# Conditioned bidirectional selective state-space block with folded projections, in float32

A Trainium2 kernel in raw Bass, and a series of changes to it. Each change is traced through the code, then its result is given.

The kernel runs in two blocks, `setup_kernel` and `ssm_kernel`, which pass weights, parameters and tokens through DRAM scratch. In `setup_kernel` the tensor engine folds 16 weight tiles (`NF`) through alternating PSUM banks and computes the conditioning products in `modulate`. The scalar engine copies banks out, GPSIMD supplies reciprocal roots and skip rows, and the vector engine normalises eight token chunks two at a time into `xn2`, whose first part has held `wada` until then. In `ssm_kernel` the engines walk the same sequence of units over batches, segments and channel tiles, with softplus, decay, scan and gating spread over the engines. Within a block, the order between engines and DMAs is written by hand as semaphore increments and counted waits.

## The inputs

The reference program's inputs, by name, type and shape:

~~~text
x: float32 [4, 1024, 512]
cond_2048: float32 [4, 1024]
cond_1024: float32 [4, 512]
L0_cond_norm1_g: float32 [512]
L0_cond_norm1_b: float32 [512]
L0_cond_norm2_g: float32 [512]
L0_cond_norm2_b: float32 [512]
L0_cond_Wx: float32 [1024, 512]
L0_cond_bx: float32 [1024]
L0_cond_Wz: float32 [1024, 512]
L0_cond_bz: float32 [1024]
L0_cond_Wf: float32 [512, 1024]
L0_cond_bf: float32 [512]
L0_cond_Wada: float32 [1536, 1024]
L0_cond_bada: float32 [1536]
L0_cond_Wc1: float32 [1024, 1024]
L0_cond_bc1: float32 [1024]
L0_cond_Wc2: float32 [1024, 1024]
L0_cond_bc2: float32 [1024]
L0_cond_Wdbc1: float32 [96, 1024]
L0_cond_Wdt1: float32 [1024, 64]
L0_cond_bdt1: float32 [1024]
L0_cond_Alog1: float32 [1024, 16]
L0_cond_Dp1: float32 [1024]
L0_cond_Wdbc2: float32 [96, 1024]
L0_cond_Wdt2: float32 [1024, 64]
L0_cond_bdt2: float32 [1024]
L0_cond_Alog2: float32 [1024, 16]
L0_cond_Dp2: float32 [1024]
~~~

## The kernel

This version passes the check below. Parts that the changes do not touch are left out, as marked.

~~~python
import concourse.bass as bass
from concourse import mybir
from contextlib import ExitStack
fp32 = mybir.dt.float32
ALU = mybir.AluOpType
ACT = mybir.ActivationFunctionType
B, S, D, E, N, R = 4, 1024, 512, 1024, 16, 64
P = 128
TC = 512
NC = B * S // TC
DT = D // P
ET = E // P
KE = E // P
TB = TC // P
NG = 4
GR = N // NG
RD = R + 2 * N
SEGS = 4
HALF = [0, 1, 1, 0]
UPB = SEGS * ET
LOW = -40.0
EPS = 1e-5
PA, PBZ, PBD, PDP, PBX, NP_ = 0, N, N + 1, N + 2, N + 3, N + 4
class Count:
    def __init__(self, b, i, per_b, per_i, c):
        self.b, self.i, self.per_b, self.per_i, self.c = b, i, per_b, per_i, c
    def __add__(self, o):
        if isinstance(o, int):
            return Count(self.b, self.i, self.per_b, self.per_i, self.c + o)
        return Count(self.b, self.i, self.per_b + o.per_b, self.per_i + o.per_i, self.c + o.c)
    def __sub__(self, o):
        return self + o * -1
    def __mul__(self, k):
        return Count(self.b, self.i, self.per_b * k, self.per_i * k, self.c * k)
    __rmul__ = __mul__
    def value(self):
        assert self.c >= 0 and self.per_b >= 0 and self.per_i >= 0
        v = self.c
        if self.per_i:
            v = self.i * self.per_i + v
        if self.per_b:
            v = self.b * self.per_b + v
        return v
def value(x):
    return x if isinstance(x, int) else x.value()
def setup_kernel(nc, t, scratch):
    with ExitStack() as ctx:
        def sb(name, shape):
            return ctx.enter_context(nc.sbuf_tensor(name, shape, fp32))
        def sem(name):
            return ctx.enter_context(nc.semaphore(name))
        gate = t["gate"]
        ident = t["ident"]
        xn2 = sb("xn2", [P, NC * TB, D])
        wada = xn2[:, 0:24, :].rearrange("p a d -> p (a d)").rearrange("p (k m) -> p k m", k=KE)
        wz = sb("wz", [P, KE, D])
        gs = sb("gs", [P, B, 2, D])
        wct = sb("wct", [P, 2, KE, P])
        wcz = sb("wcz", [P, 2, D])
        wczt = sb("wczt", [P, 2, D])
        xin = sb("xin", [P, 2, TB, D])
        xsk = sb("xsk", [P, TB, D])
        wdbc = sb("wdbc", [P, 2, KE, RD])
        wproj = sb("wproj", [P, 2, DT, RD])
        dbo = sb("dbo", [RD, 2, TC])
        bfb = sb("bfb", [P, D])
        par = sb("par", [P, 2, ET, NP_])
        rows = sb("rows", [B, 6, D])
        ct = sb("ct", [P, KE * B])
        cc = sb("cc", [P, KE * B])
        cols = sb("cols", [P, 3, DT])
        bz = sb("bz", [P, KE])
        dbias = sb("dbias", [RD, 2])
        st = sb("st", [P, TB, 6])
        mv = sb("mv", [P, TB, 2])
        ve = sb("ve", [P, TB])
        rs = sb("rs", [P, TB])
        mhalf = sb("mhalf", [P, TB])
        pad = sb("pad", [P, 1])
        gain = sb("gain", [P, D])
        shift = sb("shift", [P, D])
        ps = [ctx.enter_context(nc.psum_tensor(f"ps{i}", [P, TC], fp32)) for i in range(8)]
        c_in, wada_in, rows_in, fold_in, cols_in = (sem(n) for n in
                                                    ("c_in", "wada_in", "rows_in", "fold_in", "cols_in"))
        wz_in = sem("wz_in")
        wct_in = [sem(f"wct_in{j}") for j in range(2)]
        id_ready, gs_out, gs_in, par_out = (sem(n) for n in ("id_ready", "gs_out", "gs_in", "par_out"))
        cc_step, silu_ready, ada_mm, row_step, par_ready = (sem(n) for n in (
            "cc_step", "silu_ready", "ada_mm", "row_step", "par_ready"))
        gate_ready, fold_mm, wcz_ready, bcz_ready, wczt_mm, wczt_ready = (sem(n) for n in (
            "gate_ready", "fold_mm", "wcz_ready", "bcz_ready", "wczt_mm", "wczt_ready"))
        proj_ready, bias_ready, bias_mm = (sem(n) for n in ("proj_ready", "bias_ready", "bias_mm"))
        wcz_out = [sem(f"wcz_out{j}") for j in range(2)]
        x_in = [sem(f"x_in{j}") for j in range(2)]
        stats_step, ve_ready, rs_ready, gain_ready, n1_ready, x1_ready, xsk_ready, n2_ready, xsk_out = (
            sem(n) for n in ("stats_step", "ve_ready", "rs_ready", "gain_ready", "n1_ready", "x1_ready",
                             "xsk_ready", "n2_ready", "xsk_out"))
        xnt_mm, xnt_ready, dbc_mm, dbo_ready = (sem(n) for n in (
            "xnt_mm", "xnt_ready", "dbc_mm", "dbo_ready"))
        xnt_out = sem("xnt_out")
        dbo_out = [sem(f"dbo_out{j}") for j in range(2)]
        block = ctx.enter_context(nc.Block())
        def xn_tile(c, d):
            return xn2[:, TB * c:TB * (c + 1), d * P:(d + 1) * P]
        NF = 2 * ET
        FA = 4
        FX = NF + 1 - NC
        @block.sync
        def _(sp):
            sp.dma_start(ct[:], t["cT"]).then_inc(c_in, 16)
            def load_small():
                for n, (src, m) in enumerate((("g1", 0), ("b1", 0), ("bada", 0), ("bada", 1))):
                    sp.dma_start(rows[:, n, :], t[src][m * D:(m + 1) * D].partition_broadcast(B)).then_inc(rows_in, 16)
                sp.dma_start(bz[:], t["bz"]).then_inc(fold_in, 16)
                sp.dma_start(wdbc[:], t["wdbcT"]).then_inc(fold_in, 16)
                sp.dma_start(par[:], t["par"]).then_inc(fold_in, 16)
                for n, name in enumerate(("g2", "b2", "bgate")):
                    sp.dma_start(cols[:, n, :], t[name]).then_inc(cols_in, 16)
                sp.dma_start(bfb[:], t["bf"].partition_broadcast(P)).then_inc(cols_in, 16)
            def gain_round_trip():
                sp.wait_ge(row_step, 4)
                sp.dma_start(scratch["gs"], rows[:, 4:6, :]).then_inc(gs_out, 16)
                sp.wait_ge(gs_out, 16)
                sp.dma_start(gs[:].rearrange("p b m d -> p (b m d)"),
                             scratch["gs"].rearrange("b m d -> (b m d)").partition_broadcast(P)).then_inc(gs_in, 16)
            def store_tokens(c):
                sp.wait_ge(xnt_ready, DT * (c + 1))
                for d in range(DT):
                    sp.dma_start(scratch["xn"][c, :, d, :].rearrange("p (j t) -> p j t", j=TB),
                                 xn_tile(c, d)).then_inc(xnt_out, 16)
            for f in range(NF):
                if f >= 2:
                    sp.wait_ge(bias_mm, f - 1)
                sp.dma_start(wct[:, f % 2], t["wcT"][f]).then_inc(wct_in[f % 2], 16)
                if f == 1:
                    load_small()
                if f in (1, 2):
                    half = slice((f - 1) * KE // 2, f * KE // 2)
                    sp.dma_start(wada[:, half, :], t["wadaT"][:, half, :]).then_inc(wada_in, 16)
                if f == FA + 1:
                    gain_round_trip()
                if f >= FX + 1:
                    store_tokens(f - FX - 1)
                if f >= 3:
                    g = f - 3
                    sp.wait_ge(wczt_ready, g + 1)
                    sp.dma_start(scratch["wz"][g], wczt[:, g % 2, :]).then_inc(wcz_out[g % 2], 16)
            for c in range(NF - FX - 1, NC):
                store_tokens(c)
            for g in range(NF - 3, NF):
                sp.wait_ge(wczt_ready, g + 1)
                sp.dma_start(scratch["wz"][g], wczt[:, g % 2, :]).then_inc(wcz_out[g % 2], 16)
            sp.wait_ge(par_ready, 2)
            sp.wait_ge(bcz_ready, NF)
            sp.dma_start(scratch["par"].rearrange("f p n -> p f n"),
                         par[:].rearrange("p a e n -> p (a e) n")).then_inc(par_out, 16)
            for c in range(NC):
                for d in range(2):
                    sp.wait_ge(dbo_ready, 2 * c + d + 1)
                    sp.dma_start(scratch["dl"][d, c], dbo[0:R, d, :]).then_inc(dbo_out[d], 16)
                    sp.dma_start(scratch["bc"][d, c], dbo[R:RD, d, :]).then_inc(dbo_out[d], 16)
            sp.wait_ge(par_out, 16)
            for j in range(2):
                sp.wait_ge(wcz_out[j], 16 * NF // 2)
                sp.wait_ge(dbo_out[j], 32 * NC)
            sp.wait_ge(xnt_out, 16 * DT * NC)
        @block.gpsimd
        def _(pool):
            nc.gpsimd.memset(mhalf[:], -0.5)
            nc.gpsimd.memset(ident[:], 0.0).then_inc(id_ready, 1)
            pool.wait_ge(id_ready, 1)
            nc.gpsimd.affine_select(out=ident[:], in_=ident[:], compare_op=ALU.not_equal, fill=1.0, base=0,
                                    pattern=[[-1, P]], channel_multiplier=1).then_inc(id_ready, 1)
            pool.wait_ge(wada_in, 32)
            for k in range(2):
                pool.dma_start(xin[:, k], t["x"][k]).then_inc(x_in[k], 16)
            pool.wait_ge(gs_in, 16)
            pool.wait_ge(cols_in, 64)
            with pool.Fori(0, NC // 2) as b:
                for k in range(2):
                    c = 2 * b + k
                    for half in range(2):
                        pool.wait_ge(ve_ready, 2 * c + half + 1)
                        nc.gpsimd.tensor_tensor(rs[:], ve[:], mhalf[:], ALU.pow).then_inc(rs_ready, 1)
                    pool.wait_ge(x1_ready, TB * c + TB)
                    pool.wait_ge(xsk_out, 16 * c)
                    for j in range(TB):
                        last = nc.gpsimd.tensor_tensor(xsk[:, j, :], xin[:, k, j, :], bfb[:], ALU.add)
                    last.then_inc(xsk_ready, 1)
                    pool.wait_ge(xsk_ready, c + 1)
                    pool.dma_start(scratch["xs"][c], xsk[:]).then_inc(xsk_out, 16)
                    pool.wait_ge(n2_ready, TB * (c + 1))
                    pool.dma_start(xin[:, k], t["x"][c + 2]).then_inc(x_in[k], 16)
            for k in range(2):
                pool.wait_ge(x_in[k], 16 * (NC // 2 + 1))
            pool.wait_ge(xsk_out, 16 * NC)
        @block.scalar
        def _(act):
            act.dma_start(wz[:], t["Wz"]).then_inc(wz_in, 16)
            nc.scalar.preload_act_table_set("natural_log_exp_and_others")
            act.wait_ge(cc_step, 1)
            nc.scalar.activation(cc[:], cc[:], ACT.Exp, scale=-1.0).then_inc(cc_step, 1)
            act.wait_ge(cc_step, 2)
            nc.scalar.activation(cc[:], cc[:], ACT.Ln, bias=1.0).then_inc(cc_step, 1)
            act.wait_ge(cc_step, 3)
            nc.scalar.activation(cc[:], cc[:], ACT.Exp, scale=-1.0).then_inc(cc_step, 1)
            act.wait_ge(fold_in, 48)
            nc.scalar.activation(par[:, :, :, PA:PA + N].rearrange("p a e n -> p (a e) n"),
                                 par[:, :, :, PA:PA + N].rearrange("p a e n -> p (a e) n"),
                                 ACT.Exp).then_inc(par_ready, 1)
            act.wait_ge(cols_in, 64)
            def transposed_tokens(c):
                for d in range(DT):
                    act.wait_ge(xnt_mm, DT * c + d + 1)
                    nc.scalar.activation(xn_tile(c, d), ps[7][:].rearrange("p (j t) -> p j t", j=TB), ACT.Identity,
                                         scale=cols[:, 0, d:d + 1], bias=cols[:, 1, d:d + 1]).then_inc(xnt_ready, 1)
            for f in range(NF + 1):
                if f >= FX:
                    transposed_tokens(f - FX)
                if f < NF:
                    act.wait_ge(fold_mm, f + 1)
                    if f >= 2:
                        act.wait_ge(wczt_mm, f - 1)
                    nc.scalar.activation(wcz[:, f % 2, :], ps[f % 2][:], ACT.Copy).then_inc(wcz_ready, 1)
                    act.wait_ge(bias_mm, f + 1)
                    bcz = par[:, f // ET, f % ET, PBZ:PBZ + 1]
                    nc.scalar.activation(bcz, ps[4][:, f:f + 1], ACT.Identity, bias=bcz).then_inc(bcz_ready, 1)
                if f >= 1:
                    act.wait_ge(wczt_mm, f)
                    if f >= 3:
                        act.wait_ge(wcz_out[(f - 1) % 2], 16 * ((f - 1) // 2))
                    nc.scalar.activation(wczt[:, (f - 1) % 2, :], ps[2 + (f - 1) % 2][:], ACT.Copy).then_inc(wczt_ready, 1)
        @block.vector
        def _(dve):
            dve.wait_ge(c_in, 16)
            nc.vector.tensor_scalar(cc[:], ct[:], LOW, None, ALU.max).then_inc(cc_step, 1)
            dve.wait_ge(cc_step, 4)
            nc.vector.tensor_tensor(ct[:], ct[:], cc[:], ALU.mult).then_inc(silu_ready, 1)
            dve.wait_ge(par_ready, 1)
            nc.vector.tensor_scalar(par[:, :, :, PA:PA + N].rearrange("p a e n -> p (a e) n"),
                                    par[:, :, :, PA:PA + N].rearrange("p a e n -> p (a e) n"),
                                    -1.0, None, ALU.mult).then_inc(par_ready, 1)
            dve.wait_ge(ada_mm, 3)
            dve.wait_ge(rows_in, 64)
            nc.vector.scalar_tensor_tensor(out=rows[:, 3, :], in0=ps[7][0:B, :], scalar=1.0, in1=rows[:, 3, :],
                                           op0=ALU.add, op1=ALU.add).then_inc(row_step, 1)
            nc.vector.tensor_tensor(rows[:, 2, :], ps[6][0:B, :], rows[:, 2, :], ALU.add).then_inc(row_step, 1)
            dve.wait_ge(row_step, 2)
            nc.vector.tensor_tensor(rows[:, 4, :], rows[:, 0, :], rows[:, 3, :], ALU.mult)
            nc.vector.tensor_tensor(rows[:, 1, :], rows[:, 1, :], rows[:, 3, :], ALU.mult).then_inc(row_step, 1)
            dve.wait_ge(row_step, 3)
            nc.vector.tensor_tensor(rows[:, 5, :], rows[:, 1, :], rows[:, 2, :], ALU.add).then_inc(row_step, 1)
            dve.wait_ge(cols_in, 64)
            for d in range(DT):
                nc.vector.tensor_scalar(gate[:, :, d], ps[4][:, NF + d * B:NF + (d + 1) * B], cols[:, 2, d:d + 1], None,
                                        ALU.add).then_inc(gate_ready, 1)
            dve.wait_ge(gs_in, 16)
            def normalise(c, b, k):
                for half in range(2):
                    for j in range(TB):
                        if half == 0 and j == 0:
                            dve.wait_ge(x_in[k], 16 * (b + 1))
                        if half == 1:
                            dve.wait_ge(x1_ready, TB * c + j + 1)
                        nc.vector.bn_stats(st[:, j, :], xin[:, k, j, :]).then_inc(stats_step, 1)
                    dve.wait_ge(stats_step, 16 * c + 8 * half + TB)
                    nc.vector.memset(pad[:], 0.0)
                    for j in range(TB):
                        nc.vector.bn_aggr(mv[:, j, :], st[:, j, :]).then_inc(stats_step, 1)
                    dve.wait_ge(stats_step, 16 * c + 8 * half + 8)
                    nc.vector.tensor_scalar(ve[:], mv[:, :, 1], EPS, None, ALU.add).then_inc(ve_ready, 1)
                    if half == 0:
                        for j in range(TB):
                            nc.vector.scalar_tensor_tensor(out=xin[:, k, j, :], in0=xin[:, k, j, :], scalar=mv[:, j, 0:1],
                                                           in1=gain[:], op0=ALU.subtract, op1=ALU.mult).then_inc(n1_ready, 1)
                        dve.wait_ge(rs_ready, 2 * c + 1)
# ... lines 277 to 286 left out
                nc.vector.tensor_copy(gain[:], gs[:, bass.ds(b, 1), 0, :])
                nc.vector.tensor_copy(shift[:], gs[:, bass.ds(b, 1), 1, :]).then_inc(gain_ready, 1)
                dve.wait_ge(gain_ready, b + 1)
                for k in range(2):
                    normalise(2 * b + k, b, k)
            for d in range(2):
                dve.wait_ge(wczt_mm, ET * (d + 1))
                nc.vector.tensor_copy(wproj[:, d].rearrange("p a r -> p (a r)"), ps[5 + d][:, 0:DT * RD]).then_inc(proj_ready, 1)
            for d in range(2):
                nc.vector.tensor_copy(dbias[:, d:d + 1], ps[5 + d][0:RD, DT * RD:DT * RD + 1]).then_inc(bias_ready, 1)
            dve.wait_ge(bias_ready, 2)
            for c in range(NC):
                for d in range(2):
                    dve.wait_ge(dbc_mm, 2 * c + d + 1)
                    if c >= 1:
                        dve.wait_ge(dbo_out[d], 32 * c)
                    nc.vector.tensor_scalar(dbo[:, d, :], ps[d][0:RD, :], dbias[:, d:d + 1], None,
                                            ALU.add).then_inc(dbo_ready, 1)
        @block.tensor
        def _(pe):
            def modulate():
                pe.wait_ge(silu_ready, 1)
                pe.wait_ge(wada_in, 32)
                pe.wait_ge(bcz_ready, FA)
                for d in range(DT):
                    for k in range(KE):
                        last = nc.tensor.matmul(ps[4][:, NF + d * B:NF + (d + 1) * B],
                                                wada[:, k, 2 * D + d * P:2 * D + (d + 1) * P],
                                                ct[:, k * B:(k + 1) * B], start=(k == 0), stop=(k == KE - 1),
                                                skip_group_check=True)
                last.then_inc(ada_mm, 1)
                for m in range(2):
                    for k in range(KE):
                        last = nc.tensor.matmul(ps[6 + m][0:B, :], ct[:, k * B:(k + 1) * B], wada[:, k, m * D:(m + 1) * D],
                                                start=(k == 0), stop=(k == KE - 1))
                    last.then_inc(ada_mm, 1)
            def transposed(f):
                d, e = f // ET, f % ET
                pe.wait_ge(wcz_ready, f + 1)
                if f >= 2:
                    pe.wait_ge(wczt_ready, f - 1)
                for k in range(DT):
                    last = nc.tensor.matmul(ps[2 + f % 2][:, k * P:(k + 1) * P], wcz[:, f % 2, k * P:(k + 1) * P],
                                            ident[:], start=True, stop=True, is_transpose=True)
                for k in range(DT):
                    nc.tensor.matmul(ps[5 + d][:, k * RD:(k + 1) * RD], wcz[:, f % 2, k * P:(k + 1) * P],
                                     wdbc[:, d, e, :], start=(e == 0 and k == 0), stop=(e == ET - 1),
                                     skip_group_check=True)
                pe.wait_ge(bcz_ready, f + 1)
                last = nc.tensor.matmul(ps[5 + d][0:RD, DT * RD:DT * RD + 1], wdbc[:, d, e, :],
                                        par[:, d, e, PBZ:PBZ + 1], start=False, stop=(e == ET - 1),
                                        skip_group_check=True)
                last.then_inc(wczt_mm, 1)
            def transpose_tokens(c, d):
                pe.wait_ge(n2_ready, TB * (c + 1))
                if c + d > 0:
                    pe.wait_ge(xnt_ready, DT * c + d)
                for j in range(TB):
                    last = nc.tensor.matmul(ps[7][:, j * P:(j + 1) * P], xn2[:, TB * c + j, d * P:(d + 1) * P],
                                            ident[:], start=True, stop=True, is_transpose=True)
                last.then_inc(xnt_mm, 1)
            pe.wait_ge(wz_in, 16)
            pe.wait_ge(id_ready, 2)
            for f in range(NF + 1):
                if f == FA:
                    modulate()
                if f < NF:
                    pe.wait_ge(wct_in[f % 2], 16 * (f // 2 + 1))
                    if f >= 2:
                        pe.wait_ge(wcz_ready, f - 1)
                for k in range(KE):
                    if f < NF:
                        last = nc.tensor.matmul(ps[f % 2][:], wct[:, f % 2, k, :], wz[:, k, :],
                                                start=(k == 0), stop=(k == KE - 1))
                        if k == KE - 1:
                            last.then_inc(fold_mm, 1)
                    if f >= FX and k % 2 == 1:
                        transpose_tokens(f - FX, k // 2)
                if f >= 1:
                    transposed(f - 1)
                if f == FA:
                    pe.wait_ge(gate_ready, DT)
                    pe.wait_ge(row_step, 2)
                if f == 0:
                    pe.wait_ge(fold_in, 48)
                if f < NF:
                    for k in range(KE):
                        last = nc.tensor.matmul(ps[4][:, f:f + 1], wct[:, f % 2, k, :], bz[:, k:k + 1],
                                                start=(k == 0), stop=(k == KE - 1), skip_group_check=True)
                    last.then_inc(bias_mm, 1)
            pe.wait_ge(wcz_ready, NF)
            pe.wait_ge(proj_ready, 2)
            pe.wait_ge(xnt_ready, DT * NC)
            for c in range(NC):
                for d in range(2):
                    if c >= 1:
                        pe.wait_ge(dbo_ready, 2 * (c - 1) + d + 1)
                    for k in range(DT):
                        last = nc.tensor.matmul(ps[d][0:RD, :], wproj[:, d, k, :], xn_tile(c, k),
                                                start=(k == 0), stop=(k == DT - 1))
                    last.then_inc(dbc_mm, 1)
def ssm_kernel(nc, t, scratch):
    with ExitStack() as ctx:
        def sb(name, shape):
            return ctx.enter_context(nc.sbuf_tensor(name, shape, fp32))
        def sem(name):
            return ctx.enter_context(nc.semaphore(name))
# ... lines 394 to 401 left out
        wtail = sb("wtail", [P, 2, D])
        par = sb("upar", [P, 2, NP_])
        u, delta, du, ud = (sb(n, [P, 2, TC]) for n in ("u", "delta", "du", "ud"))
        soft = sb("soft", [P, TC])
# ... lines 406 to 412 left out
        yps = [ctx.enter_context(nc.psum_tensor(f"yps{j}", [P, TC], fp32)) for j in range(2)]
        zps = ctx.enter_context(nc.psum_tensor("zps", [P, TC], fp32))
        dps = ctx.enter_context(nc.psum_tensor("dps", [P, TC], fp32))
        ops = [ctx.enter_context(nc.psum_tensor(f"ops{d}", [P, TC], fp32)) for d in range(DT)]
        unit_in, tail_in, xn_in, ym_in, ym_out = ([sem(f"{n}{j}") for j in range(2)] for n in (
            "unit_in", "tail_in", "xn_in", "ym_in", "ym_out"))
        b_in = [sem(f"b_in{g}") for g in range(GR)]
        c_in = [sem(f"c_in{g}") for g in range(GR)]
        xskip_in, res_in, res_out = sem("xskip_in"), sem("res_in"), sem("res_out")
        z_mm, d_mm, group_done, tr_mm, tail_mm, init_mm = (sem(n) for n in (
            "z_mm", "d_mm", "group_done", "tr_mm", "tail_mm", "init_mm"))
        u_ready, d_read, soft_step, soft_ready, ud_ready, decay_ready, mx_ready, sig_step, sig_ready = (
            sem(n) for n in ("u_ready", "d_read", "soft_step", "soft_ready", "ud_ready", "decay_ready",
                             "mx_ready", "sig_step", "sig_ready"))
        delta_ready, du_ready, scanned, prod_ready, y_read, clamp_ready, act_ready, y_ready, res_ready = (
            sem(n) for n in ("delta_ready", "du_ready", "scanned", "prod_ready", "y_read",
                             "clamp_ready", "act_ready", "y_ready", "res_ready"))
        carried, saved, dbu_ready = sem("carried"), sem("saved"), sem("dbu_ready")
        block = ctx.enter_context(nc.Block())
        def done(count):
            return value(count + 1)
        class Unit:
            def __init__(self, b, db, s, i, n, final=False):
                def count(per_b, per_i, c):
                    return Count(b, i, per_b, per_i if n in (1, 2) else 0, c + db * per_b)
# ... lines 438 to 463 left out
            def rest(b, final):
                for s in range(SEGS):
                    if s > 0:
                        unit(Unit(b, 0, s, None, 0, final))
                    with eng.Fori(0, (ET - 2) // 2) as i:
                        unit(Unit(b, 0, s, i, 1, final))
                        unit(Unit(b, 0, s, i, 2, final))
                    unit(Unit(b, 0, s, None, ET - 1, final))
# ... lines 472 to 478 left out
        def _(sp):
            for s in (res_out, *ym_out):
                sp.sem_inc(s, 16)
            def row(count):
                v = value(count)
                return v if isinstance(v, int) else sp.snap(v)
            def load_weights(j, tile):
                sp.dma_start(wzs[:, j, :], scratch["wz"][tile]).then_inc(unit_in[j], 16)
                sp.dma_start(wdt[:, j, :], t["wdtT"][tile]).then_inc(unit_in[j], 16)
            def load_parameters(j, tile):
                sp.dma_start(par[:, j, :], scratch["par"][tile]).then_inc(unit_in[j], 16)
            def load_tokens(chunk, s):
                sp.dma_start(xn[:, s % 2], scratch["xn"][chunk]).then_inc(xn_in[s % 2], 16)
                sp.dma_start(dl[:, s % 2, :], scratch["dl"][s // 2, chunk]).then_inc(xn_in[s % 2], 16)
            def load_row_group(which, chunk, s, g):
                rows = scratch["bc"][s // 2, chunk, N * which + NG * g:N * which + NG * (g + 1), :]
                sp.dma_start(bcb[:, which, g].rearrange("p n t -> p (n t)"),
                             rows.rearrange("n t -> (n t)").partition_broadcast(P)
                             ).then_inc((b_in, c_in)[which][g], 16)
            load_weights(0, 0)
# ... lines 499 to 503 left out
            def reload_rows(which, g, q, chunk, s):
                sp.wait_ge((dbu_ready, prod_ready)[which], value(GR * q + g + 1))
                load_row_group(which, chunk, s, g)
# ... lines 507 to 554 left out
            def store_result(chunk, segments):
                sp.wait_ge(res_ready, done(DT * segments))
                sp.dma_start(t["out"][chunk], res[:]).then_inc(res_out, 16)
# ... lines 558 to 567 left out
            def delta_product(j, s, q, qs, b_seg):
                pe.wait_ge(unit_in[j], value(48 * (qs + 1)))
                pe.wait_ge(xn_in[s % 2], value(32 * (b_seg + 1)))
                pe.wait_ge(d_read, done(q))
                nc.tensor.matmul(dps[:], wdt[:, j, :], dl[:, s % 2, :], start=True, stop=True).then_inc(d_mm, 1)
            def z_product(j, s):
                for k in range(DT):
                    last = nc.tensor.matmul(zps[:], wzs[:, j, k * P:(k + 1) * P], xn[:, s % 2, k, :],
                                            start=(k == 0), stop=(k == DT - 1))
                last.then_inc(z_mm, 1)
            def transpose_y(j, q):
                pe.wait_ge(y_read, value(q + 3))
                for k in range(TB):
                    last = nc.tensor.matmul(zps[:, k * P:(k + 1) * P], ym[:, j, 0, k * P:(k + 1) * P], ident[:],
                                            start=True, stop=True, is_transpose=True)
                last.then_inc(tr_mm, 1)
            def project(j, v, qs, stop):
                pe.wait_ge(tail_in[j], value(16 * (qs + 1)))
                pe.wait_ge(y_ready, done(v + 1))
                for d in range(DT):
                    last = nc.tensor.matmul(ops[d][:], wtail[:, j, d * P:(d + 1) * P], ygate[:, j, :],
                                            start=False, stop=stop, skip_group_check=True)
                last.then_inc(tail_mm, 1)
            def transpose_group(j, q, g):
                pe.wait_ge(prod_ready, value(GR * q + g + 1))
                for n in range(NG):
                    for k in range(TB):
                        last = nc.tensor.matmul(yps[j][:, k * P:(k + 1) * P], state[:, g, n, k * P:(k + 1) * P],
                                                ident[:], start=False, stop=(g == GR - 1 and n == NG - 1),
                                                is_transpose=True, skip_group_check=True)
                last.then_inc(group_done, 1)
# ... lines 599 to 647 left out
        def _(act):
            nc.scalar.preload_act_table_set("natural_log_exp_and_others")
            for s in (d_read, u_ready, decay_ready, mx_ready):
                act.sem_inc(s, 1)
            def start_delta(j, q, qs):
                act.wait_ge(unit_in[j], value(48 * (qs + 1)))
                act.wait_ge(d_mm, value(q + 1))
                nc.scalar.activation(soft[:], dps[:], ACT.Abs, bias=par[:, j, PBD:PBD + 1]).then_inc(soft_step, 1)
                nc.scalar.activation(delta[:, j, :], dps[:], ACT.Relu, bias=par[:, j, PBD:PBD + 1]).then_inc(d_read, 1)
                act.wait_ge(soft_step, value(2 * q + 1))
                nc.scalar.activation(soft[:], soft[:], ACT.Exp, scale=-1.0).then_inc(soft_step, 1)
                act.wait_ge(soft_step, value(2 * q + 2))
                nc.scalar.activation(soft[:], soft[:], ACT.Ln, bias=1.0).then_inc(soft_ready, 1)
            def read_z(j, q):
                act.wait_ge(z_mm, value(q + 1))
                nc.scalar.activation(u[:, j, :], zps[:], ACT.Identity, bias=par[:, j, PBZ:PBZ + 1]).then_inc(u_ready, 1)
                act.wait_ge(u_ready, done(q + 1))
                if q != 0:
                    act.wait_ge(group_done, value(GR * q))
                nc.scalar.activation(ud[:, j, :], u[:, j, :], ACT.Copy, scale=par[:, j, PDP:PDP + 1]).then_inc(ud_ready, 1)
            def unit(x):
                for g in range(GR):
                    if g == 0:
                        act.wait_ge(delta_ready, value(x.q + 1))
                    act.wait_ge(scanned, value(GR * x.q + g + 1))
                    for n in range(NG):
                        m = NG * g + n
                        last = nc.scalar.activation(decay[:, g % 2, n, :], delta[:, x.j, :], ACT.Exp,
                                                    scale=par[:, x.j, PA + m:PA + m + 1])
                    last.then_inc(decay_ready, 1)
                    if g == 1 and x.has_next:
                        act.wait_ge(decay_ready, done(GR * x.q))
                        start_delta(1 - x.j, x.q + 1, x.next_qs)
                    if g == 2 and x.has_next:
                        read_z(1 - x.j, x.q + 1)
                    if g == 2 and x.prev_forward:
                        if x.prev_s == 0:
                            act.wait_ge(y_ready, done(2 * ET * x.b))
                        act.wait_ge(ym_out[1 - x.j], value(16 * (x.prev_qs - x.b * ET + 1)))
                        act.wait_ge(group_done, value(GR * (x.q + 1)))
                        act.wait_ge(y_read, value(x.q + 1))
                        nc.scalar.activation(ym[:, 1 - x.j, 0, :], yps[1 - x.j][:], ACT.Copy).then_inc(y_read, 1)
                    if g == 3 and x.prev_forward:
                        act.wait_ge(clamp_ready, value(x.f))
                        nc.scalar.activation(sig[:], sig[:], ACT.Exp, scale=-1.0).then_inc(sig_step, 1)
                        act.wait_ge(sig_step, value(2 * x.f - 1))
                        nc.scalar.activation(sig[:], sig[:], ACT.Ln, bias=1.0).then_inc(sig_step, 1)
                        act.wait_ge(sig_step, value(2 * x.f))
                        nc.scalar.activation(sig[:], sig[:], ACT.Exp, scale=-1.0).then_inc(sig_ready, 1)
                if not x.backward:
                    act.wait_ge(tail_mm, done(x.q + 1))
                    act.wait_ge(act_ready, done(x.f))
                    nc.scalar.activation(mx[:], zps[:], ACT.Identity, bias=par[:, x.j, PBX:PBX + 1]).then_inc(mx_ready, 1)
            start_delta(0, 0, 0)
            read_z(0, 0)
            units(act, unit)
        @block.gpsimd
        def _(pool):
            def unit(x):
                for g in range(GR):
                    if g == 0:
                        pool.wait_ge(delta_ready, value(x.q + 1))
                        pool.wait_ge(u_ready, done(x.q + 1))
                        nc.gpsimd.tensor_tensor(du[:, x.j, :], delta[:, x.j, :], u[:, x.j, :], ALU.mult).then_inc(du_ready, 1)
                        pool.wait_ge(du_ready, value(x.q + 1))
                    pool.wait_ge(b_in[g], value(16 * (x.b * SEGS + x.s + 1)))
                    pool.wait_ge(group_done, value(GR * x.q + g + 1))
                    nc.gpsimd.tensor_tensor(state[:, g], bcb[:, 0, g],
                                            du[:, x.j:x.j + 1, :].broadcast_to([P, NG, TC]),
                                            ALU.mult).then_inc(dbu_ready, 1)
            units(pool, unit)
        @block.vector
        def _(dve):
# ... lines 721 to 724 left out
            def finish_delta(j, q):
                dve.wait_ge(soft_ready, value(q + 1))
                nc.vector.tensor_tensor(delta[:, j, :], delta[:, j, :], soft[:], ALU.add).then_inc(delta_ready, 1)
            def sum_y(j, q, qs, b):
                dve.wait_ge(group_done, value(GR * (q + 2)))
                dve.wait_ge(ym_in[j], value(16 * (qs - b * ET - ET + 1)))
                dve.wait_ge(y_read, value(q + 2))
                nc.vector.tensor_tensor(ym[:, j, 0, :], yps[j][:], ym[:, j, 0, :], ALU.add).then_inc(y_read, 1)
            def gate_y(j, v, tails):
                dve.wait_ge(tr_mm, done(v + 1))
                dve.wait_ge(tail_mm, done(tails))
                nc.vector.tensor_tensor(ygate[:, j, :], zps[:], ym[:, j, 1, :], ALU.mult).then_inc(y_ready, 1)
            def results(b, w, tails):
                dve.wait_ge(tail_mm, done(tails))
                dve.wait_ge(res_in, value(16 * (w + 1)))
                for d in range(DT):
                    nc.vector.scalar_tensor_tensor(out=res[:, d, :], in0=ops[d][:], scalar=gate[:, bass.ds(value(b), 1), d],
                                                   in1=res[:, d, :], op0=ALU.mult, op1=ALU.add).then_inc(res_ready, 1)
# ... lines 743 to 746 left out
                def scan(g, n):
                    m = NG * g + n
                    h = state[:, g, n, ::step]
                    return nc.vector.tensor_tensor_scan(h, decay[:, g % 2, n, ::step], h,
                                                        first_state[:, x.j, m:m + 1] if second else 0.0,
                                                        ALU.mult, ALU.add)
                def save_carry(g):
                    edge = 0 if x.backward else TC - 1
                    dve.wait_ge(scanned, value(GR * x.q + g + 3))
                    if x.first and g == 0:
                        dve.wait_ge(carried, done(ET * x.direction))
                    nc.vector.tensor_copy(carry[:, bass.ds(value(x.tile * N + NG * g), NG)],
                                          state[:, g, :, edge]).then_inc(saved, 1)
                def product(g):
                    dve.wait_ge(c_in[g], value(16 * (x.b * SEGS + x.s + 1)))
                    dve.wait_ge(scanned, value(GR * x.q + g + 3))
                    if not second:
                        dve.wait_ge(saved, value(firsts * GR + g + 1))
                    nc.vector.tensor_tensor(state[:, g], state[:, g], bcb[:, 1, g], ALU.mult).then_inc(prod_ready, 1)
# ... lines 766 to 810 left out
def build(nc, t):
    with ExitStack() as ctx:
        scratch = {
            "gs": nc.dram_tensor("gs_s", (B, 2, D), fp32).ap(),
            "wz": nc.dram_tensor("wz_s", (2 * ET, P, D), fp32).ap(),
            "par": nc.dram_tensor("par_s", (2 * ET, P, NP_), fp32).ap(),
            "xn": nc.dram_tensor("xn_s", (NC, P, DT, TC), fp32).ap(),
            "dl": nc.dram_tensor("dl_s", (2, NC, R, TC), fp32).ap(),
            "bc": nc.dram_tensor("bc_s", (2, NC, 2 * N, TC), fp32).ap(),
            "xs": nc.dram_tensor("xs_s", (NC, P, TB, D), fp32).ap(),
            "ym": nc.dram_tensor("ym_s", (2, ET, P, 2, TC), fp32).ap(),
        }
        t["gate"] = ctx.enter_context(nc.sbuf_tensor("gate", [P, B, DT], fp32))
        t["ident"] = ctx.enter_context(nc.sbuf_tensor("ident", [P, P], fp32))
        setup_kernel(nc, t, scratch)
        ssm_kernel(nc, t, scratch)
def kernel(**inputs):
# ... lines 828 to 831 left out
    def tiles(m):
        return m.reshape(m.shape[0] // P, P, *m.shape[1:]).swapaxes(0, 1)
    x = a["x"]
    xc = x.reshape(NC, TB, P, D).transpose(0, 2, 1, 3)
    par = np.concatenate([np.concatenate([
        tiles(a[f"Alog{d}"]),
        *(tiles(a[n].reshape(E, 1)) for n in (f"bc{d}", f"bdt{d}", f"Dp{d}", "bx"))], axis=2)[:, None]
        for d in (1, 2)], axis=1)
    arrays = {
        "x": np.concatenate([xc, xc[:2]]),
        "xT": x.reshape(B, 2, TC, DT, P).transpose(0, 1, 4, 3, 2).reshape(NC, P, DT, TC),
        "cT": tiles(a["cond_2048"].T).reshape(P, KE * B),
        "wadaT": tiles(a["Wada"].T),
        "g1": a["norm1_g"], "b1": a["norm1_b"], "bada": a["bada"], "bf": a["bf"],
        "g2": a["norm2_g"].reshape(DT, P).T, "b2": a["norm2_b"].reshape(DT, P).T,
        "bgate": a["bada"][2 * D:].reshape(DT, P).T,
        "Wz": tiles(a["Wz"]), "bz": a["bz"].reshape(KE, P).T,
        "wcT": np.concatenate([a[f"Wc{d}"].reshape(ET, P, KE, P).transpose(0, 3, 2, 1) for d in (1, 2)]),
        "wdbcT": np.stack([tiles(a[f"Wdbc{d}"].T) for d in (1, 2)], axis=1),
        "wdtT": np.concatenate([a[f"Wdt{d}"].reshape(ET, P, R).transpose(0, 2, 1) for d in (1, 2)]),
        "wxT": a["Wx"].reshape(ET, P, DT, P).transpose(0, 3, 2, 1).reshape(ET, P, D),
        "wfT": a["Wf"].T.reshape(ET, P, D),
        "par": par,
    }
    nc = bacc.Bacc("TRN2", target_bir_lowering=False, num_devices=1)
    feed, t = {}, {}
    for name, v in arrays.items():
        v = np.ascontiguousarray(v)
        feed[f"in_{name}"] = v
        t[name] = nc.dram_tensor(f"in_{name}", v.shape, mybir.dt.from_np(v.dtype), kind="ExternalInput").ap()
    t["out"] = nc.dram_tensor("out_t", (NC, P, DT, TC), fp32, kind="ExternalOutput").ap()
# ... lines 863 to 866 left out
~~~

## The check

Each version is built for the chip and then run in the instruction-level simulator with its race detector on. The run must end, and the outputs must be finite and agree with the reference within bounds. A version can fail by a data race (a PSUM bank conflict among them), a semaphore race, a deadlock, NaN or inf, wrong values, a read of memory that it has not written, or a refusal by the build. The simulator fills memory that was never written with NaN and refuses most reads of bytes that still belong to an earlier tile.

## Change 1, to the kernel above

~~~diff
--- before.py
+++ after.py
@@ -171,7 +171,6 @@
             pool.wait_ge(id_ready, 1)
             nc.gpsimd.affine_select(out=ident[:], in_=ident[:], compare_op=ALU.not_equal, fill=1.0, base=0,
                                     pattern=[[-1, P]], channel_multiplier=1).then_inc(id_ready, 1)
-            pool.wait_ge(wada_in, 32)
             for k in range(2):
                 pool.dma_start(xin[:, k], t["x"][k]).then_inc(x_in[k], 16)
             pool.wait_ge(gs_in, 16)
~~~

The change removes the GPSIMD engine's wait for `wada_in` to reach 32 before it issues the first two loads of `x` into `xin`. Two things are to be checked: whether the first two slots of `xin` are free to be written before `wada` has landed, and whether the writes of tokens into `xn2` stay ordered after the load of `wada` and the reads in `modulate`.

`xin` is its own allocation, `sb("xin", [P, 2, TB, D])`, while `wada` is a view of `xn2`. The two loads are the first writes of `xin[:, 0]` and `xin[:, 1]`; the next load into a slot follows `pool.wait_ge(n2_ready, TB * (c + 1))`. The vector engine first reads slot `k` after `dve.wait_ge(x_in[k], 16 * (b + 1))`, which is 16 at `b` 0 and is supplied by one load. Both slots are free from the start.

The vector engine calls `normalise` only after `dve.wait_ge(gs_in, 16)`. The sync engine raises `gs_in` after `row_step` 4, and the first `row_step` stands behind `dve.wait_ge(ada_mm, 3)`. The third `ada_mm` comes from the last matmul that reads `wada`, and all of them follow `pe.wait_ge(wada_in, 32)`, which needs both halves. The scalar engine writes `xn_tile` after `xnt_mm`, raised from `f` 9 on, after `modulate` at `f` 4. The token writes stay ordered without the removed wait.

Verdict: it passes the check.

Result: the version passed the check.

## Change 2, on top of change 1

~~~diff
--- before.py
+++ after.py
@@ -82,7 +82,6 @@
         ps = [ctx.enter_context(nc.psum_tensor(f"ps{i}", [P, TC], fp32)) for i in range(8)]
         c_in, wada_in, rows_in, fold_in, cols_in = (sem(n) for n in
                                                     ("c_in", "wada_in", "rows_in", "fold_in", "cols_in"))
-        wz_in = sem("wz_in")
         wct_in = [sem(f"wct_in{j}") for j in range(2)]
         id_ready, gs_out, gs_in, par_out = (sem(n) for n in ("id_ready", "gs_out", "gs_in", "par_out"))
         cc_step, silu_ready, ada_mm, row_step, par_ready = (sem(n) for n in (
@@ -103,20 +102,19 @@
         def xn_tile(c, d):
             return xn2[:, TB * c:TB * (c + 1), d * P:(d + 1) * P]
         NF = 2 * ET
-        FA = 4
+        FA = 2
         FX = NF + 1 - NC
         @block.sync
         def _(sp):
             sp.dma_start(ct[:], t["cT"]).then_inc(c_in, 16)
-            def load_small():
-                for n, (src, m) in enumerate((("g1", 0), ("b1", 0), ("bada", 0), ("bada", 1))):
-                    sp.dma_start(rows[:, n, :], t[src][m * D:(m + 1) * D].partition_broadcast(B)).then_inc(rows_in, 16)
-                sp.dma_start(bz[:], t["bz"]).then_inc(fold_in, 16)
-                sp.dma_start(wdbc[:], t["wdbcT"]).then_inc(fold_in, 16)
-                sp.dma_start(par[:], t["par"]).then_inc(fold_in, 16)
-                for n, name in enumerate(("g2", "b2", "bgate")):
-                    sp.dma_start(cols[:, n, :], t[name]).then_inc(cols_in, 16)
-                sp.dma_start(bfb[:], t["bf"].partition_broadcast(P)).then_inc(cols_in, 16)
+            for n, (src, m) in enumerate((("g1", 0), ("b1", 0), ("bada", 0), ("bada", 1))):
+                sp.dma_start(rows[:, n, :], t[src][m * D:(m + 1) * D].partition_broadcast(B)).then_inc(rows_in, 16)
+            sp.dma_start(bz[:], t["bz"]).then_inc(fold_in, 16)
+            sp.dma_start(wdbc[:], t["wdbcT"]).then_inc(fold_in, 16)
+            sp.dma_start(par[:], t["par"]).then_inc(fold_in, 16)
+            for n, name in enumerate(("g2", "b2", "bgate")):
+                sp.dma_start(cols[:, n, :], t[name]).then_inc(cols_in, 16)
+            sp.dma_start(bfb[:], t["bf"].partition_broadcast(P)).then_inc(cols_in, 16)
             def gain_round_trip():
                 sp.wait_ge(row_step, 4)
                 sp.dma_start(scratch["gs"], rows[:, 4:6, :]).then_inc(gs_out, 16)
@@ -132,11 +130,6 @@
                 if f >= 2:
                     sp.wait_ge(bias_mm, f - 1)
                 sp.dma_start(wct[:, f % 2], t["wcT"][f]).then_inc(wct_in[f % 2], 16)
-                if f == 1:
-                    load_small()
-                if f in (1, 2):
-                    half = slice((f - 1) * KE // 2, f * KE // 2)
-                    sp.dma_start(wada[:, half, :], t["wadaT"][:, half, :]).then_inc(wada_in, 16)
                 if f == FA + 1:
                     gain_round_trip()
                 if f >= FX + 1:
@@ -195,7 +188,8 @@
             pool.wait_ge(xsk_out, 16 * NC)
         @block.scalar
         def _(act):
-            act.dma_start(wz[:], t["Wz"]).then_inc(wz_in, 16)
+            act.dma_start(wz[:], t["Wz"]).then_inc(fold_in, 16)
+            act.dma_start(wada, t["wadaT"]).then_inc(wada_in, 16)
             nc.scalar.preload_act_table_set("natural_log_exp_and_others")
             act.wait_ge(cc_step, 1)
             nc.scalar.activation(cc[:], cc[:], ACT.Exp, scale=-1.0).then_inc(cc_step, 1)
@@ -203,7 +197,7 @@
             nc.scalar.activation(cc[:], cc[:], ACT.Ln, bias=1.0).then_inc(cc_step, 1)
             act.wait_ge(cc_step, 3)
             nc.scalar.activation(cc[:], cc[:], ACT.Exp, scale=-1.0).then_inc(cc_step, 1)
-            act.wait_ge(fold_in, 48)
+            act.wait_ge(fold_in, 64)
             nc.scalar.activation(par[:, :, :, PA:PA + N].rearrange("p a e n -> p (a e) n"),
                                  par[:, :, :, PA:PA + N].rearrange("p a e n -> p (a e) n"),
                                  ACT.Exp).then_inc(par_ready, 1)
@@ -239,7 +233,7 @@
             nc.vector.tensor_scalar(par[:, :, :, PA:PA + N].rearrange("p a e n -> p (a e) n"),
                                     par[:, :, :, PA:PA + N].rearrange("p a e n -> p (a e) n"),
                                     -1.0, None, ALU.mult).then_inc(par_ready, 1)
-            dve.wait_ge(ada_mm, 3)
+            dve.wait_ge(ada_mm, 2)
             dve.wait_ge(rows_in, 64)
             nc.vector.scalar_tensor_tensor(out=rows[:, 3, :], in0=ps[7][0:B, :], scalar=1.0, in1=rows[:, 3, :],
                                            op0=ALU.add, op1=ALU.add).then_inc(row_step, 1)
@@ -250,6 +244,7 @@
             dve.wait_ge(row_step, 3)
             nc.vector.tensor_tensor(rows[:, 5, :], rows[:, 1, :], rows[:, 2, :], ALU.add).then_inc(row_step, 1)
             dve.wait_ge(cols_in, 64)
+            dve.wait_ge(ada_mm, 3)
             for d in range(DT):
                 nc.vector.tensor_scalar(gate[:, :, d], ps[4][:, NF + d * B:NF + (d + 1) * B], cols[:, 2, d:d + 1], None,
                                         ALU.add).then_inc(gate_ready, 1)
@@ -305,7 +300,7 @@
         def _(pe):
             def modulate():
                 pe.wait_ge(silu_ready, 1)
-                pe.wait_ge(wada_in, 32)
+                pe.wait_ge(wada_in, 16)
                 pe.wait_ge(bcz_ready, FA)
                 for d in range(DT):
                     for k in range(KE):
@@ -344,7 +339,7 @@
                     last = nc.tensor.matmul(ps[7][:, j * P:(j + 1) * P], xn2[:, TB * c + j, d * P:(d + 1) * P],
                                             ident[:], start=True, stop=True, is_transpose=True)
                 last.then_inc(xnt_mm, 1)
-            pe.wait_ge(wz_in, 16)
+            pe.wait_ge(fold_in, 64)
             pe.wait_ge(id_ready, 2)
             for f in range(NF + 1):
                 if f == FA:
@@ -366,8 +361,6 @@
                 if f == FA:
                     pe.wait_ge(gate_ready, DT)
                     pe.wait_ge(row_step, 2)
-                if f == 0:
-                    pe.wait_ge(fold_in, 48)
                 if f < NF:
                     for k in range(KE):
                         last = nc.tensor.matmul(ps[4][:, f:f + 1], wct[:, f % 2, k, :], bz[:, k:k + 1],
~~~

The change moves the small loads and `wada` to the start, counts `Wz` on `fold_in`, sets `FA` to 2 and splits the vector engine's wait on `ada_mm` into 2 and 3. Two things are to be checked: whether `ps[6]` and `ps[7]` are complete when `ada_mm` reaches 2, and whether `bcz_ready` at `FA` keeps `modulate` off `ps[4]` until earlier bias columns are read.

`modulate` signals three times in order: the gate groups in `ps[4]` bring `ada_mm` to 1, `m` 0 in `ps[6]` brings it to 2, and `m` 1 in `ps[7]` brings it to 3. After `dve.wait_ge(ada_mm, 2)` and `dve.wait_ge(rows_in, 64)`, the vector engine's first instruction reads `ps[7][0:B, :]`; the next reads `ps[6]`. The new wait for 3 stands after all the row instructions.

At 2, `ps[6]` is complete, but the eight matmuls into `ps[7]` are queued behind the one that signalled. `ps[7]` has no earlier writer: `modulate` runs at `f` 2, and `transpose_tokens` first writes that bank at `f` 9 (`FX`). The read of `ps[7]` therefore meets a bank that was never written; a chip could read stale or partial sums.

`bcz_ready` holds. Before `f` 2 only bias columns 0 and 1 of `ps[4]` are written, and the scalar engine raises `bcz_ready` once per column it reads, so 2 covers both.

Verdict: it reads memory that it has not written, or goes out of bounds.

Result: the version read memory that it had not written, or went out of bounds.

~~~text
RuntimeError: Attempt to read data for psum tensor ps7 (id: 8) accessed memory that's uninitialized
~~~

## Change 3, on top of change 1

~~~diff
--- before.py
+++ after.py
@@ -82,7 +82,6 @@
         ps = [ctx.enter_context(nc.psum_tensor(f"ps{i}", [P, TC], fp32)) for i in range(8)]
         c_in, wada_in, rows_in, fold_in, cols_in = (sem(n) for n in
                                                     ("c_in", "wada_in", "rows_in", "fold_in", "cols_in"))
-        wz_in = sem("wz_in")
         wct_in = [sem(f"wct_in{j}") for j in range(2)]
         id_ready, gs_out, gs_in, par_out = (sem(n) for n in ("id_ready", "gs_out", "gs_in", "par_out"))
         cc_step, silu_ready, ada_mm, row_step, par_ready = (sem(n) for n in (
@@ -103,20 +102,19 @@
         def xn_tile(c, d):
             return xn2[:, TB * c:TB * (c + 1), d * P:(d + 1) * P]
         NF = 2 * ET
-        FA = 4
+        FA = 2
         FX = NF + 1 - NC
         @block.sync
         def _(sp):
             sp.dma_start(ct[:], t["cT"]).then_inc(c_in, 16)
-            def load_small():
-                for n, (src, m) in enumerate((("g1", 0), ("b1", 0), ("bada", 0), ("bada", 1))):
-                    sp.dma_start(rows[:, n, :], t[src][m * D:(m + 1) * D].partition_broadcast(B)).then_inc(rows_in, 16)
-                sp.dma_start(bz[:], t["bz"]).then_inc(fold_in, 16)
-                sp.dma_start(wdbc[:], t["wdbcT"]).then_inc(fold_in, 16)
-                sp.dma_start(par[:], t["par"]).then_inc(fold_in, 16)
-                for n, name in enumerate(("g2", "b2", "bgate")):
-                    sp.dma_start(cols[:, n, :], t[name]).then_inc(cols_in, 16)
-                sp.dma_start(bfb[:], t["bf"].partition_broadcast(P)).then_inc(cols_in, 16)
+            for n, (src, m) in enumerate((("g1", 0), ("b1", 0), ("bada", 0), ("bada", 1))):
+                sp.dma_start(rows[:, n, :], t[src][m * D:(m + 1) * D].partition_broadcast(B)).then_inc(rows_in, 16)
+            sp.dma_start(bz[:], t["bz"]).then_inc(fold_in, 16)
+            sp.dma_start(wdbc[:], t["wdbcT"]).then_inc(fold_in, 16)
+            sp.dma_start(par[:], t["par"]).then_inc(fold_in, 16)
+            for n, name in enumerate(("g2", "b2", "bgate")):
+                sp.dma_start(cols[:, n, :], t[name]).then_inc(cols_in, 16)
+            sp.dma_start(bfb[:], t["bf"].partition_broadcast(P)).then_inc(cols_in, 16)
             def gain_round_trip():
                 sp.wait_ge(row_step, 4)
                 sp.dma_start(scratch["gs"], rows[:, 4:6, :]).then_inc(gs_out, 16)
@@ -132,11 +130,6 @@
                 if f >= 2:
                     sp.wait_ge(bias_mm, f - 1)
                 sp.dma_start(wct[:, f % 2], t["wcT"][f]).then_inc(wct_in[f % 2], 16)
-                if f == 1:
-                    load_small()
-                if f in (1, 2):
-                    half = slice((f - 1) * KE // 2, f * KE // 2)
-                    sp.dma_start(wada[:, half, :], t["wadaT"][:, half, :]).then_inc(wada_in, 16)
                 if f == FA + 1:
                     gain_round_trip()
                 if f >= FX + 1:
@@ -195,7 +188,8 @@
             pool.wait_ge(xsk_out, 16 * NC)
         @block.scalar
         def _(act):
-            act.dma_start(wz[:], t["Wz"]).then_inc(wz_in, 16)
+            act.dma_start(wz[:], t["Wz"]).then_inc(fold_in, 16)
+            act.dma_start(wada, t["wadaT"]).then_inc(wada_in, 16)
             nc.scalar.preload_act_table_set("natural_log_exp_and_others")
             act.wait_ge(cc_step, 1)
             nc.scalar.activation(cc[:], cc[:], ACT.Exp, scale=-1.0).then_inc(cc_step, 1)
@@ -203,7 +197,7 @@
             nc.scalar.activation(cc[:], cc[:], ACT.Ln, bias=1.0).then_inc(cc_step, 1)
             act.wait_ge(cc_step, 3)
             nc.scalar.activation(cc[:], cc[:], ACT.Exp, scale=-1.0).then_inc(cc_step, 1)
-            act.wait_ge(fold_in, 48)
+            act.wait_ge(fold_in, 64)
             nc.scalar.activation(par[:, :, :, PA:PA + N].rearrange("p a e n -> p (a e) n"),
                                  par[:, :, :, PA:PA + N].rearrange("p a e n -> p (a e) n"),
                                  ACT.Exp).then_inc(par_ready, 1)
@@ -305,7 +299,7 @@
         def _(pe):
             def modulate():
                 pe.wait_ge(silu_ready, 1)
-                pe.wait_ge(wada_in, 32)
+                pe.wait_ge(wada_in, 16)
                 pe.wait_ge(bcz_ready, FA)
                 for d in range(DT):
                     for k in range(KE):
@@ -344,7 +338,7 @@
                     last = nc.tensor.matmul(ps[7][:, j * P:(j + 1) * P], xn2[:, TB * c + j, d * P:(d + 1) * P],
                                             ident[:], start=True, stop=True, is_transpose=True)
                 last.then_inc(xnt_mm, 1)
-            pe.wait_ge(wz_in, 16)
+            pe.wait_ge(fold_in, 64)
             pe.wait_ge(id_ready, 2)
             for f in range(NF + 1):
                 if f == FA:
@@ -366,8 +360,6 @@
                 if f == FA:
                     pe.wait_ge(gate_ready, DT)
                     pe.wait_ge(row_step, 2)
-                if f == 0:
-                    pe.wait_ge(fold_in, 48)
                 if f < NF:
                     for k in range(KE):
                         last = nc.tensor.matmul(ps[4][:, f:f + 1], wct[:, f % 2, k, :], bz[:, k:k + 1],
~~~

The change moves the small loads and a single load of `wada` to the start, counts `Wz` on `fold_in` with a total of 64, and sets `FA` to 2. Two things are to be checked: whether `fold_in` at 64 covers every load its waiters read, and whether `modulate` at the new `FA` touches `ps[4]` only after the bias columns already written there are read.

`fold_in` has four increments of 16: `Wz` from the scalar queue, and `bz`, `wdbc` and `par` from the sync queue. Both waiters, `act.wait_ge(fold_in, 64)` and `pe.wait_ge(fold_in, 64)`, ask for the whole total, so none of the four can be missing when either passes. That covers `par` for the `Exp`, and `wz`, `bz` and `wdbc` for the matmuls. `wada` is now one load of 16, and `modulate` waits for 16.

At `f` 2 the tensor engine has written bias columns 0 and 1 of `ps[4]`. The scalar engine reads column `f` after `bias_mm` reaches `f + 1` and then raises `bcz_ready`, so `pe.wait_ge(bcz_ready, FA)` at 2 means both are read. Neither read needs `modulate`, so the wait is reachable. `modulate` writes columns 16 to 31, and bias column 2 waits for `gate_ready` at 4, when all four gate reads are done. `gain_round_trip` moves to `f` 3 and needs `row_step` 4, which depends on no later sync load.

Verdict: it passes the check.

Result: the version passed the check.

## Change 4, on top of change 3

~~~diff
--- before.py
+++ after.py
@@ -175,7 +175,8 @@
                         pool.wait_ge(ve_ready, 2 * c + half + 1)
                         nc.gpsimd.tensor_tensor(rs[:], ve[:], mhalf[:], ALU.pow).then_inc(rs_ready, 1)
                     pool.wait_ge(x1_ready, TB * c + TB)
-                    pool.wait_ge(xsk_out, 16 * c)
+                    if k == 1:
+                        pool.wait_ge(xsk_out, 16 * c)
                     for j in range(TB):
                         last = nc.gpsimd.tensor_tensor(xsk[:, j, :], xin[:, k, j, :], bfb[:], ALU.add)
                     last.then_inc(xsk_ready, 1)
@@ -183,6 +184,7 @@
                     pool.dma_start(scratch["xs"][c], xsk[:]).then_inc(xsk_out, 16)
                     pool.wait_ge(n2_ready, TB * (c + 1))
                     pool.dma_start(xin[:, k], t["x"][c + 2]).then_inc(x_in[k], 16)
+                pool.wait_ge(xsk_out, 16 * c + 16)
             for k in range(2):
                 pool.wait_ge(x_in[k], 16 * (NC // 2 + 1))
             pool.wait_ge(xsk_out, 16 * NC)
~~~

The change makes the wait on `xsk_out` before the writes of `xsk` apply only when `k` is 1, and adds a wait for `16 * c + 16` at the end of each `Fori` iteration. Two things are to be checked: whether each chunk's store from `xsk` has finished before the next chunk overwrites it, and whether the added wait's count is reached by stores already issued.

Chunk `c` is `2 * b + k`, and each chunk's store raises `xsk_out` by 16. For `k` 1 the wait `pool.wait_ge(xsk_out, 16 * c)` remains; at `c` = 2b + 1 it asks for 32b + 16, the full count of chunks 0 to 2b. For `k` 0 the wait before the writes is gone. At `b` 0 it asked for 0, since no store existed yet. At each later `b` the previous iteration ended on the added wait, with `c` left at 2(b - 1) + 1, so it asked for 32b, which is exactly the dropped count 16 * 2b. Every overwrite of `xsk` follows the completed store of the chunk before it.

The added wait in iteration `b` asks for 32b + 32. By then chunks 0 to 2b + 1 have been issued, 2b + 2 stores of 16, so the count is reached by stores already on their way. The reload of `xin[:, k]` is issued above the wait, so the vector engine's input is not held back. The last iteration waits for 128, the same as `16 * NC`.

Verdict: it passes the check.

Result: the version passed the check.

## Change 5, on top of change 3

~~~diff
--- before.py
+++ after.py
@@ -197,7 +197,7 @@
             nc.scalar.activation(cc[:], cc[:], ACT.Ln, bias=1.0).then_inc(cc_step, 1)
             act.wait_ge(cc_step, 3)
             nc.scalar.activation(cc[:], cc[:], ACT.Exp, scale=-1.0).then_inc(cc_step, 1)
-            act.wait_ge(fold_in, 64)
+            act.wait_ge(fold_in, 48)
             nc.scalar.activation(par[:, :, :, PA:PA + N].rearrange("p a e n -> p (a e) n"),
                                  par[:, :, :, PA:PA + N].rearrange("p a e n -> p (a e) n"),
                                  ACT.Exp).then_inc(par_ready, 1)
~~~

The change lowers the count of `fold_in` that the scalar engine waits for, before its `Exp` over the `PA` columns of `par`, from 64 to 48. Two things are to be checked: whether the later updates of the `PBZ` column of `par` are ordered after its load, and whether `fold_in` at 48 implies that `par` has landed when the `Exp` reads it.

The scalar engine updates the `PBZ` column in the instruction that writes `bcz`, after `act.wait_ge(bias_mm, f + 1)`. The tensor engine raises `bias_mm` only after `pe.wait_ge(fold_in, 64)`, the total of all four loads, so `par` has landed before any `PBZ` update.

`fold_in` receives 16 from `Wz` on the scalar queue and 16 each from `bz`, `wdbc` and `par` on the sync queue. The `Exp` over the `PA` columns now waits for 48, which is three of the four. If `Wz`, `bz` and `wdbc` land first, the count goes 16, 32, 48 and the wait passes while `par`, last of the three on the sync queue, is still in flight. If `bz`, `wdbc` and `par` land first, the same 48 is met without `Wz`.

Nothing earlier on the scalar engine settles it: the `cc_step` waits trace back to `c_in` alone, which counts `ct`. The wait on `fold_in` can be met by different sets of loads, and one of them lets the `Exp` read and write `par` before its load arrives.

Verdict: it fails with a semaphore race.

Result: the version failed with a semaphore race.

~~~text
SemaphoreRace: Activation (I-339) waits for semaphore $103 fold_in >= 48, which can be met by Activation (I-329) (incremented it to 16), SP (I-57) (incremented it to 32), SP (I-58) (incremented it to 48) and also by SP (I-57) (incremented it to 32), SP (I-58) (incremented it to 48), SP (I-59) (incremented it to 64): on hardware the wait may pass after either.
~~~
